# A change to a kernel

A Trainium2 kernel in raw Bass. Each change is traced through the code before it is run; then its result is given, and at the end why.

## The inputs

From the reference program:

~~~python
kernel_name = 'mk_flamingo_gated_d1_seqx_r4_7b7fe6'
~~~

The reference program's inputs, by name, type and shape:

~~~text
x: float32 [2, 1024, 256]
ctx_768: float32 [2, 154, 192]
g_xattn: float32 [1]
g_ffn: float32 [1]
L0_xattn_Wq: float32 [256, 1024]
L0_xattn_Wk: float32 [192, 1024]
L0_xattn_Wv: float32 [192, 1024]
L0_xattn_Wo: float32 [1024, 256]
L0_xattn_bo: float32 [256]
L0_ffn_ln_gamma: float32 [256]
L0_ffn_ln_beta: float32 [256]
L0_ffn_router_w: float32 [8, 256]
L0_ffn_gate_up_w: float32 [8, 1024, 256]
L0_ffn_down_w: float32 [8, 256, 512]
~~~

## The kernel

This version passes the check below. Parts that the changes do not touch are left out, as marked.

~~~python
from contextlib import ExitStack
import concourse.bass as bass
from concourse import mybir
ALU = mybir.AluOpType
ACT = mybir.ActivationFunctionType
F32 = mybir.dt.float32
F32R = mybir.dt.float32r
BF16 = mybir.dt.bfloat16
I32 = mybir.dt.int32
U32 = mybir.dt.uint32
U16 = mybir.dt.uint16
AX_X = mybir.AxisListType.X
P = 128
LN_EPS = 1e-5
ROUTER_EPS = 1e-8
CLAMP = 10000.0
def at_least(eng, sem, value):
    if not isinstance(value, int) or value > 0:
        eng.wait_ge(sem, value)
def pick(buf, t):
# ... lines 21 to 26 stand in the diff
    INNER = Wq.shape[1]
    DH = 64
    H = INNER // DH
    E = rwT.shape[1]
    FF2 = guT.shape[2]
    FF = FF2 // 2
    N = B * SEQ
    NT = N // P
    CK = CD // 2
    KD = D // P
    KF = FF // P
    HQ = 4
    UPT = H // HQ
    TPI, GPI = 4, 2
    UPI = UPT * TPI
    NI = NT // TPI
# ... lines 43 to 47 left out
    NBLK = -(-PW // P)
    LASTB = PW - (NBLK - 1) * P
    pieces = [(b, j) for b in range(NBLK) for j in range(HQ) if j * NKB < min((b + 1) * P, PW) and (j + 1) * NKB > b * P]
    blk_cols = [[k for k, pc in enumerate(pieces) if pc[0] == b] for b in range(NBLK)]
    VC = len(pieces) * DH
    REG = N + P
# ... lines 54 to 59 stand in the diff
        def sem(name):
            return ctx.enter_context(nc.semaphore(name))
# ... lines 62 to 91 stand in the diff
            wq_hi = asb("wq_hi", [P, KD, INNER], F32R)
            wq_lo = asb("wq_lo", [P, KD, INNER], F32R)
            wo_hi = asb("wo_hi", [P, INNER // P, D], F32R)
            wo_lo = asb("wo_lo", [P, INNER // P, D], F32R)
            k_hi = asb("k_hi", [P, H // 2, B, 2 * NKB], F32R)
# ... lines 97 to 100 left out
            xn = asb("xn", [P, 2, 2, D])
            xT_hi = asb("xT_hi", [P, KD, GT], F32R)
            xT_lo = asb("xT_lo", [P, KD, GT], F32R)
            with ExitStack() as early:
                wk = early.enter_context(nc.sbuf_tensor("wk", [CK, 2, INNER], F32))
                wq_raw = early.enter_context(nc.sbuf_tensor("wq_raw", [P, KD, INNER], F32))
            q_hi, q_lo = [None, None], [None, None]
# ... lines 108 to 113 stand in the diff
            rsum = asb("rsum", [P, H // 2])
            pT = [asb(f"pT{n}", [P, NBLK, P]) for n in range(2)]
            o_sb = asb("o_sb", [P, INNER])
            oT_hi = asb("oT_hi", [P, INNER // P, P], F32R)
            oT_lo = asb("oT_lo", [P, INNER // P, P], F32R)
# ... lines 119 to 126 left out
            lg = asb("lg", [P, TPI, E]); lmax = asb("lmax", [P, TPI]); lsh = asb("lsh", [P, TPI, E]); ex = asb("ex", [P, TPI, E])
            esum = asb("esum", [P, TPI]); erec = asb("erec", [P, TPI]); pr = [asb(f"pr{n}", [P, TPI, E]) for n in range(2)]
            gate = asb("gate", [P, 2, TPI]); pick1 = asb("pick1", [P, 2, TPI, E]); top = asb("top", [P, TPI, E]); topm = asb("topm", [P, TPI])
            chosen = asb("chosen", [P, TPI, E], BF16)
# ... lines 131 to 139 stand in the diff
            FIRST_BANK = [0, 1, 0, 1, 0]
            TURN, LOGIT, COUNT = 11, 12, 14
            LG0 = 2 * P
            def tile_at(i, n):
# ... lines 144 to 146 left out
            def _(sp):
                for b in range(B):
                    sp.dma_start(ctx_pad[:, b, :, P:P + NKB], ctxT[b].rearrange("(c p) k -> p c k", p=CK)).then_inc(s["ctx_in"], 16)
                sp.dma_start(wk[:, :, :], Wk.rearrange("(c p) n -> p c n", p=CK)).then_inc(s["wk_in"], 16)
                for n in (0, 2, 1, 3):
                    sp.dma_start(x1[:, 4 * n:4 * n + 4, :], x.rearrange("b (t p) d -> p (b t) d", p=P)[:, 4 * n:4 * n + 4, :]).then_inc(s["x_in"][n], 16)
                    if n == 0:
                        sp.dma_start(wq_raw[:, :, :], Wq.rearrange("(c p) n -> p c n", p=P)).then_inc(s["wq_in"], 16)
                        sp.dma_start(wv[:, :, :], Wv.rearrange("(c p) n -> p c n", p=CK)).then_inc(s["wv_in"], 16)
                for dst, src in ((gx, g_x), (gf, g_f), (bo_b, bo), (gamma_b, gamma), (beta_b, beta)):
                    sp.dma_start(dst[:, :], src.partition_broadcast(P)).then_inc(s["small_in"], 16)
                sp.dma_start(rw[:, :, :], rwT.rearrange("(c p) e -> p c e", p=P)).then_inc(s["small_in"], 16)
                sp.dma_start(wo_raw[:, :, :], Wo.rearrange("(c p) n -> p c n", p=P)).then_inc(s["wo_in"], 16)
                sp.wait_ge(s["zero"], 1)
                sp.dma_start(queue[DUMMY:DUMMY + P, :], zrow[:, :]).then_inc(s["zero_q"], 16)
                sp.dma_start(out[N:N + P, :], zrow[:, 0:D]).then_inc(s["zero_q"], 16)
                with sp.Fori(0, NI) as i:
                    sp.wait_ge(s["out0"], i + 1)
                    for b in range(B):
                        dst = out[bass.ds((b * (SEQ // P) + 2 * i) * P, 2 * P), :].rearrange("(t p) d -> p t d", p=P)
# ... lines 167 to 172 stand in the diff
                nc.gpsimd.memset(ctx_pad[:, :, :, P + NKB:], 0.0).then_inc(s["const"], 1)
                nc.gpsimd.memset(ident[:, :], 0.0)
                nc.gpsimd.memset(before[:, :], 1.0)
                nc.gpsimd.memset(ones[:, :], 1.0)
# ... lines 177 to 182 left out
                nc.gpsimd.drain()
                nc.gpsimd.affine_select(out=ident[:, :], in_=ident[:, :], compare_op=ALU.not_equal, fill=1.0,
                                        base=0, pattern=[[-1, P]], channel_multiplier=1)
                nc.gpsimd.affine_select(out=before[:, :], in_=before[:, :], compare_op=ALU.is_gt, fill=0.0,
# ... lines 187 to 193 stand in the diff
                    nc.gpsimd.tensor_tensor(vare[:, par, :], mv[:, par, :, 1], eps[:, 0:2], ALU.add)
                    nc.gpsimd.drain()
                    nc.gpsimd.tensor_tensor(rstd[:, par, :], vare[:, par, :], neg_half[:, 0:2], ALU.pow).then_inc(s["xrstd"], 1)
                rstd_step(0, 0)
                rstd_step(0, 1)
                pool.wait_ge(s["wq_in"], 16)
                for c in range(KD):
                    nc.gpsimd.tensor_copy(wq_hi[:, c, :], wq_raw[:, c, :]).then_inc(s["wq_hi"], 1)
                    pool.wait_ge(s["wq_hi"], c + 1)
                    nc.gpsimd.tensor_tensor(wq_lo[:, c, :], wq_raw[:, c, :], wq_hi[:, c, :].bitcast(F32), ALU.subtract).then_inc(s["wq_lo"], 1)
                pool.wait_ge(s["tanh"], 1)
                nc.gpsimd.tensor_scalar(bo_b[:, :], bo_b[:, :], tgx[:, 0:1], None, ALU.mult)
                nc.gpsimd.drain()
                def add_bias(i, gl):
                    pool.wait_ge(s["xn"], GPI * i + gl + 1)
# ... lines 209 to 211 left out
                    last.then_inc(s["xres"], 1)
# ... lines 213 to 215 left out
                for c in range(4):
                    part = slice(2 * c, 2 * c + 2)
                    nc.gpsimd.tensor_copy(wo_hi[:, part, :], wo_raw[:, part, :]).then_inc(s["wo_split"], 1)
                    pool.wait_ge(s["wo_split"], 2 * c + 1)
                    nc.gpsimd.tensor_tensor(wo_lo[:, part, :], wo_raw[:, part, :], wo_hi[:, part, :].bitcast(F32), ALU.subtract).then_inc(s["wo_split"], 1)
                def route_rstd(i, k):
                    pool.wait_ge(s[("stat1", "stat2")[k]], i)
                    nc.gpsimd.tensor_tensor(vare_b[:, k, :], mv_b[:, k, :, 1], eps[:, 0:TPI], ALU.add)
                    nc.gpsimd.drain()
                    nc.gpsimd.tensor_tensor(rstd_b[:, k, :], vare_b[:, k, :], neg_half[:, 0:TPI], ALU.pow).then_inc(s[("rs1", "rs2")[k]], 1)
# ... lines 226 to 281 left out
            def _(pe):
# ... lines 283 to 292 left out
                def group_job(g, par, k, banks, free):
                    at = M_BANK[banks[k]]
# ... lines 295 to 316 left out
                def scores(i, u):
                    par, w = (u // 8) % 2, u % 8
                    for hf in range(2):
# ... lines 320 to 323 left out
                        tok = ((u // UPT) % 2) * P
# ... lines 325 to 331 left out
                def transpose_probs(i, u):
# ... lines 333 to 336 left out
                    for b in range(NBLK):
                        rows = P if b < NBLK - 1 else LASTB
                        dst = (TA if b < 3 else TB)[0:rows, (b % 3) * P:(b % 3 + 1) * P]
# ... lines 340 to 343 left out
                def attend(i, u, waits=False):
# ... lines 345 to 351 left out
                    at = O_BANK[(u % UPT) // 2]
                    col0 = (u % 2) * HQ * DH
                    g = u % UPT
                    for b in range(NBLK):
                        rows = P if b < NBLK - 1 else LASTB
# ... lines 357 to 363 left out
                def transpose_out(i, u):
                    half = (u % UPT) // 2
# ... lines 366 to 418 left out
                def slot(i, u):
# ... lines 420 to 436 left out
                    if w in JOB_SLOT and not (last and u >= 8):
                        k = JOB_SLOT[w]
                        def free():
# ... lines 440 to 466 left out
                for b in range(B):
                    for m in range(len(pieces) // 2):
                        at = bank[2 + n % 4]
                        if n >= 4:
                            pe.wait_ge(s["vdone"], n - 3)
                        for a in range(2):
                            blk, j = pieces[2 * m + a]
                            lo = P + blk * P - j * NKB
# ... lines 475 to 498 left out
            def _(act):
# ... lines 500 to 502 left out
                for m in range(H // 2):
                    act.wait_ge(s["kp"], m + 1)
                    for a in range(2):
                        half = slice(a * DH, (a + 1) * DH)
# ... lines 507 to 509 left out
                def high_part(g, k, banks, par):
                    act.wait_ge(s["proj"][k], g + 1)
                    at = M_BANK[banks[k]]
# ... lines 513 to 529 left out
                def transposed_out(i, u):
                    half = (u % UPT) // 2
# ... lines 532 to 539 left out
                def slot(i, u):
                    first = isinstance(i, int) and i == 0
                    last = isinstance(i, int) and i == NI - 1
                    if not first and u == TURN + 1:
                        turned_features(i)
                    if not first and u == LOGIT + 2:
                        router_exp(i)
                    ahead = exps(i, u + 2) if not (last and u + 2 >= UPI) else iter(())
                    next(ahead, None)
                    act.wait_ge(s["ptA"], UPI * i + u + 1)
                    nc.scalar.copy(pT[u % 2][:, 0:3, :].rearrange("p b t -> p (b t)"), TA[:, 0:3 * P]).then_inc(s["ptA_sb"], 1)
                    if u % 2 == 0 and not (first and u < UPT):
                        transposed_out(i, u)
                    next(ahead, None)
                    w, g = u % 8, GPI * i + u // 8 + 1
                    if w in JOB_SLOT and not (last and u >= 8):
                        high_part(g, JOB_SLOT[w], JOB_BANK, (u // 8 + 1) % 2)
# ... lines 557 to 565 left out
                        slot(i, u)
                for u in range(UPI):
                    slot(NI - 1, u)
                transposed_out(NI, 0)
# ... lines 570 to 575 stand in the diff
                def then(ins):
                    v.drain()
                    return ins
                for k in (k_hi, k_lo):
                    nc.vector.memset(k[DH:P, :, :, 0:NKB].bitcast(F32), 0.0)
                    last = nc.vector.memset(k[0:DH, :, :, NKB:2 * NKB].bitcast(F32), 0.0)
                last.then_inc(s["k_zero"], 1)
                def token_stats(i, gl):
# ... lines 584 to 586 left out
                    nc.vector.drain()
                    for j in range(2):
                        last = nc.vector.bn_aggr(mv[:, par, j, :], stat6[:, par, j, :])
                    last.then_inc(s["xstat"], 1)
                def normalise(i, gl):
                    par = gl % 2
                    dve.wait_ge(s["xrstd"], GPI * i + gl + 1)
# ... lines 594 to 596 left out
                    last.then_inc(s["xn"], 1)
                def low_part(g, k, banks, par):
                    dve.wait_ge(s["proj_hi"][k], g + 1)
                    at = M_BANK[banks[k]]
# ... lines 601 to 615 left out
                def scale_out(i, u):
                    half = (u % UPT) // 2
# ... lines 618 to 626 left out
                def transposed_out(i, u):
                    half = (u % UPT) // 2
                    part = slice(4 * half, 4 * half + 4)
# ... lines 630 to 676 left out
                    v.tensor_copy(xfT[:, 4:8, :].rearrange("p c t -> p (c t)"), TB[:, :]).then_inc(s["xfT_sb"][1], 1)
# ... lines 678 to 730 left out
                def slot(i, u):
                    first = isinstance(i, int) and i == 0
                    last = isinstance(i, int) and i == NI - 1
                    if not first:
                        route_step_early(i, u)
                    ahead = maxima(i, u + 2) if not (last and u + 2 >= UPI) else iter(())
                    next(ahead, None)
                    if u % 2 == 1 and not (first and u < 2):
                        scale_out(i, u - 2)
                    dve.wait_ge(s["ptB"], UPI * i + u + 1)
                    nc.vector.tensor_copy(pT[u % 2][:, 3:5, :].rearrange("p b t -> p (b t)"), TB[:, 0:2 * P]).then_inc(s["ptB_sb"], 1)
                    if u % 2 == 0 and not (first and u < UPT):
                        transposed_out(i, u)
                    next(ahead, None)
                    w, g = u % 8, GPI * i + u // 8 + 1
                    if w in JOB_SLOT and not (last and u >= 8):
                        low_part(g, JOB_SLOT[w], JOB_BANK, (u // 8 + 1) % 2)
                    if w % UPT == UPT - 1 and not (first and u < UPT):
                        add_residual(i, u)
                        if u == 3:
                            block_stats(i, TPI - 1)
                        else:
                            block_stats(i + 1, u // UPT - 1)
                    if w == 3 and not last:
                        token_stats(i + 1, u // 8)
                    if w == 6 and not last:
                        normalise(i + 1, u // 8)
                    if not first:
                        route_step(i, u)
                        route_step_late(i, u)
# ... lines 761 to 765 left out
                for m in range(H // 2):
                    dve.wait_ge(s["k_hi"], m + 1)
                    for a in range(2):
                        half, keys = slice(a * DH, (a + 1) * DH), slice(a * NKB, (a + 1) * NKB)
# ... lines 770 to 779 left out
                for b in range(B):
                    for m in range(len(pieces) // 2):
                        dve.wait_ge(s["vp"], n + 1)
                        nc.vector.tensor_copy(vdiag[:, b, :, 2 * m * DH:(2 * m + 2) * DH],
                                              bank[2 + n % 4][:, :].rearrange("p (g c) -> p g c", g=H // HQ)).then_inc(s["vdone"], 1)
                        n += 1
                nc.vector.drain()
                nc.vector.memset(TB[96:P, P:2 * P], 0.0).then_inc(s["vdone"], 1)
                for n in range(4):
                    dve.wait_ge(s["x_in"][n], 16)
# ... lines 790 to 811 left out
                v.drain()
                dve.wait_ge(s["zero"], 1)
                then(v.tensor_tensor(padf[:, :], base_cnt[:, :], region0[:, 0, :], ALU.add))
                then(v.tensor_scalar(padf[:, :], padf[:, :], lane[:, 0:1], None, ALU.add))
                v.tensor_copy(pad[:, :], padf[:, :]).then_inc(s["pads"], 1)
# ... lines 817 to 1015 stand in the diff
    import numpy as _np
    import concourse.bacc as _bacc
    from concourse import mybir as _mybir
    from concourse.bass_utils import run_bass_kernel_spmd as _run
# ... lines 1020 to 1024 left out
    B, SEQ, D = laid['x'].shape
# ... lines 1026 to 1035 left out
~~~

## The check

Each version is built for the chip and then run in the instruction-level simulator with its race detector on. The run must end, and the outputs must be finite and agree with the reference within bounds. A version can fail by a data race, a semaphore race, a deadlock, NaN or inf, wrong values, a read of memory that it has not written, or a refusal by the build. The simulator fills memory that was never written with NaN and refuses most reads of bytes that still belong to an earlier tile. The race detector takes semaphore waits and drains, with what follows from them, as order. Queue order serves between TensorE's matmuls and transposes, except in the row-tile case below; on another engine it does not order a compute instruction's write after an earlier compute instruction's read, whatever the distance. It also counts as data races, when nothing orders them, two engines on one PSUM bank and 32-partition quadrant, reads included; two matmuls from different row tiles of one tiling mode into one bank and quadrant; and two Pool instructions in which different Q7 cores both read or both write the same 16 partitions, the cores being counted from each operand's start partition. A wait on an engine's compute instruction covers its earlier compute instructions. Most reads of SBUF or PSUM bytes last written under another tensor's name are refused, padding included.

## Change 1, to the kernel above

~~~diff
--- before.py
+++ after.py
@@ -21,6 +21,10 @@
     if isinstance(t, int):
         return buf[:, t, :]
     return buf[:, bass.ds(t, 1), :].rearrange("p a d -> p (a d)")
+def pick_cols(buf, t, col, n):
+    if isinstance(t, int):
+        return buf[:, t, col:col + n]
+    return buf[:, bass.ds(t, 1), col:col + n].rearrange("p a d -> p (a d)")
 def gated_xattn_moe(nc, x, ctxT, g_x, g_f, Wq, Wk, Wv, Wo, bo, gamma, beta, rwT, guT, dnT, out):
     B, SEQ, D = x.shape
     CD, NKB = ctxT.shape[1], ctxT.shape[2]
@@ -54,6 +58,12 @@
     MT = (2 * N - E) // P + E
     DUMMY = E * REG
     RW = D + 1
+    RT = 2 * N // P // E
+    LOOPS = MT // RT
+    WCOLS = KD * FF2 + KF * D
+    WCH = 4
+    CHUNK = WCOLS // WCH
+    FIRST_CHUNKS = [(), (), (0, 1), (2, 3)]
     with ExitStack() as ctx:
         def sb(name, shape, dt=F32):
             return ctx.enter_context(nc.sbuf_tensor(name, shape, dt))
@@ -62,30 +72,51 @@
         bank = [ctx.enter_context(nc.psum_tensor(f"bank{n}", [P, 512], F32)) for n in range(8)]
         S_BANK, TA, TB, O_BANK, M_BANK = bank[0:2], bank[2], bank[3], bank[4:6], bank[6:8]
         queue = nc.dram_tensor("expert_queue", [E * REG + P, RW], F32)
-        ident = sb("ident", [P, P])
-        before = sb("before", [P, P], BF16)
-        ones = sb("ones", [P, P], BF16)
-        neg_half = sb("neg_half", [P, 8])
-        eps = sb("eps", [P, 8])
-        tie_rank = sb("tie_rank", [P, TPI, E])
-        region0 = sb("region0", [P, TPI, E])
-        token_no = sb("token_no", [P, NT], I32)
-        gx = sb("gx", [P, 1]); gf = sb("gf", [P, 1])
-        tgx = sb("tgx", [P, 1]); tgf = sb("tgf", [P, 1])
-        bo_b = sb("bo_b", [P, D]); gamma_b = sb("gamma_b", [P, D]); beta_b = sb("beta_b", [P, D])
-        rw = sb("rw", [P, KD, E])
-        table = sb("table", [P, 2, MT], U16)
-        x1 = sb("x1", [P, NT, D])
-        base_cnt = sb("base_cnt", [P, E])
         s = {}
         for name in ("const ctx_in wk_in wv_in wq_in wo_in small_in ffn_in tanh wq_hi wq_lo kp k_hi k_lo vp vdone "
                      "stat1 rs1 stat2 rs2 xin out0 out0_q xf0 xf xfT_ps logits lg_read lsh ex chosen pos_ps row_sb rows_q "
-                     "k_zero zero pads table zero_q wo_split "
+                     "k_zero zero pads order zero_q wo_split "
                      "ptA ptB ptA_sb ptB_sb pv y y_sb "
-                     "xstat xrstd xn xres").split():
+                     "xstat xrstd xn xres "
+                     "w_in w_hi w_lo eT_ps eT_hi eT_lo e_gate e_silu e_up e_hid e_hT_ps e_hT_hi e_hT_lo e_y e_ysb e_tok e_idx e_add").split():
             s[name] = sem("s_" + name)
-        for name, n in dict(xfT_sb=2, ot_hi=2, x_in=4, scores=2, smax=2, exp=2, o_sb=2, ot_ps=2, ot_sb=2, proj=5, proj_hi=5, proj_sb=5).items():
+        for name, n in dict(xq_in=2, xfT_sb=2, ot_hi=2, x_in=4, scores=2, smax=2, exp=2, o_sb=2, ot_ps=2, ot_sb=2, proj=5, proj_hi=5, proj_sb=5).items():
             s[name] = [sem(f"s_{name}{k}") for k in range(n)]
+        ident = sb("ident", [P, P])
+        gx = sb("gx", [P, 1]); gf = sb("gf", [P, 1])
+        tgx = sb("tgx", [P, 1]); tgf = sb("tgf", [P, 1])
+        table = sb("table", [P, 2, MT], U16)
+        order = sb("order", [P, E], U16)
+        with ExitStack() as fctx:
+            def fsb(name, shape, dt=F32):
+                return fctx.enter_context(nc.sbuf_tensor(name, shape, dt))
+            with ExitStack() as early:
+                w_raw = early.enter_context(nc.sbuf_tensor("w_raw", [P, E, WCOLS], F32))
+            w_lo = fsb("w_lo", [P, E, WCOLS], F32R)
+            w_hi = fsb("w_hi", [P, E, WCOLS], F32R)
+            xq = [fsb(f"xq{n}", [P, RW]) for n in range(2)]
+            tok = [fsb(f"tok{n}", [P, 1], U32) for n in range(2)]
+            to_row = fsb("to_row", [P, 1], U32); no_offset = fsb("no_offset", [P, 1], U32)
+            xqT_hi = fsb("xqT_hi", [P, KD, P], F32R)
+            xqT_lo = fsb("xqT_lo", [P, KD, P], F32R)
+            hid = [fsb(f"hid{n}", [P, FF]) for n in range(2)]
+            hidT_hi = fsb("hidT_hi", [P, KF, P], F32R)
+            hidT_lo = fsb("hidT_lo", [P, KF, P], F32R)
+            yq = [fsb(f"yq{n}", [P, D]) for n in range(2)]
+        G_BANK, U_BANK, XT_BANK, HT_BANK, Y_BANK = bank[0:2], bank[2:4], bank[4], bank[5], bank[6:8]
+        def load_weights(sp, rank):
+            e = sp.value_load(order[0:1, rank:rank + 1] if isinstance(rank, int) else order[0:1, bass.ds(rank, 1)], min_val=0, max_val=E - 1)
+            for src, col, n in ((guT, 0, KD * FF2), (dnT, KD * FF2, KF * D)):
+                w = src[bass.ds(e, 1)].rearrange("a (c p) f -> p (a c) f", p=P)
+                dst = pick_cols(w_raw, rank, col, n)
+                sp.dma_start(dst.rearrange("p (c f) -> p c f", f=src.shape[2]), w).then_inc(s["w_in"], 16)
+        def split_high(act, rank, chunk):
+            act.wait_ge(s["w_in"], 32 * (rank + 1))
+            nc.scalar.copy(pick_cols(w_hi, rank, chunk * CHUNK, CHUNK), pick_cols(w_lo, rank, chunk * CHUNK, CHUNK).bitcast(F32)).then_inc(s["w_hi"], 1)
+        def split_low(dve, rank, chunk):
+            dve.wait_ge(s["w_hi"], WCH * rank + chunk + 1)
+            nc.vector.tensor_tensor(pick_cols(w_lo, rank, chunk * CHUNK, CHUNK), pick_cols(w_lo, rank, chunk * CHUNK, CHUNK).bitcast(F32),
+                                    pick_cols(w_hi, rank, chunk * CHUNK, CHUNK).bitcast(F32), ALU.subtract).then_inc(s["w_lo"], 1)
         with ExitStack() as actx:
             def asb(name, shape, dt=F32):
                 return actx.enter_context(nc.sbuf_tensor(name, shape, dt))
@@ -108,6 +139,17 @@
             for n in (1, 0):
                 q_hi[n] = asb(f"q_hi{n}", [P, H // 2, GT], F32R)
                 q_lo[n] = asb(f"q_lo{n}", [P, H // 2, GT], F32R)
+            before = asb("before", [P, P], BF16)
+            ones = asb("ones", [P, P], BF16)
+            neg_half = asb("neg_half", [P, 8])
+            eps = asb("eps", [P, 8])
+            tie_rank = asb("tie_rank", [P, TPI, E])
+            region0 = asb("region0", [P, TPI, E])
+            token_no = asb("token_no", [P, NT], I32)
+            bo_b = asb("bo_b", [P, D]); gamma_b = asb("gamma_b", [P, D]); beta_b = asb("beta_b", [P, D])
+            rw = asb("rw", [P, KD, E])
+            x1 = asb("x1", [P, NT, D])
+            base_cnt = asb("base_cnt", [P, E])
             nmax = asb("nmax", [P, 4, HQ])
             probs = [asb(f"probs{n}", [P, PW]) for n in range(4)]
             psum_row = asb("psum_row", [P, 2, H])
@@ -131,9 +173,11 @@
             pos = asb("pos", [P, TPI, E]); posm = asb("posm", [P, 2, TPI, E]); rowf = asb("rowf", [P, 2, TPI]); row = asb("row", [P, 2, TPI], U32)
             rows = asb("rows", [P, 2, TPI, RW])
             padf = asb("padf", [P, E]); pad = asb("pad", [P, E], U32); lane = asb("lane", [P, 1]); zrow = asb("zrow", [P, RW])
-            cnt1 = asb("cnt1", [P, E]); cnti = asb("cnti", [P, E], I32); tiles = asb("tiles", [P, E]); cum = asb("cum", [P, E]); one8 = asb("one8", [P, E])
-            slot_no = asb("slot_no", [P, MT]); past = asb("past", [P, MT, E]); pastt = asb("pastt", [P, MT, E])
-            ej = asb("ej", [P, MT]); sj = asb("sj", [P, MT]); rj = asb("rj", [P, MT])
+            cnt1 = asb("cnt1", [P, E]); cnti = asb("cnti", [P, E], I32); tiles = asb("tiles", [P, E]); key = asb("key", [P, E])
+            rank_e = asb("rank_e", [P, E]); order_f = asb("order_f", [P, E]); start = asb("start", [P, E]); end = asb("end", [P, E])
+            expert_no = asb("expert_no", [P, E]); ahead_of = asb("ahead_of", [P, E, E]); at_rank = asb("at_rank", [P, E, E])
+            slot_no = asb("slot_no", [P, MT]); past = asb("past", [P, MT, E]); within = asb("within", [P, MT, E])
+            rank_j = asb("rank_j", [P, MT]); row_j = asb("row_j", [P, MT]); none_left = asb("none_left", [P, MT])
             block = actx.enter_context(nc.Block())
             JOB_SLOT = {0: 0, 1: 1, 2: 2, 4: 3, 5: 4}
             JOB_BANK = [0, 1, 0, 0, 1]
@@ -167,6 +211,12 @@
                         sp.dma_start(dst, out0[:, 2 * b:2 * b + 2, :]).then_inc(s["out0_q"], 16)
                 sp.wait_ge(s["out0_q"], 32 * NI)
                 sp.wait_ge(s["zero_q"], 32)
+                sp.wait_ge(s["order"], 1)
+                sp.wait_ge(s["pos_ps"], NI)
+                for rank in range(2):
+                    if rank > 0:
+                        sp.wait_ge(s["w_in"], 32 * rank)
+                    load_weights(sp, rank)
             @block.gpsimd
             def _(pool):
                 nc.gpsimd.memset(ctx_pad[:, :, :, 0:P], 0.0)
@@ -187,7 +237,7 @@
                                         base=0, pattern=[[1, P]], channel_multiplier=-1).then_inc(s["const"], 1)
                 nc.gpsimd.iota(lane[:, :], [[0, 1]], base=0, channel_multiplier=1, allow_small_or_imprecise_dtypes=True)
                 nc.gpsimd.iota(slot_no[:, :], [[1, MT]], base=0, channel_multiplier=0, allow_small_or_imprecise_dtypes=True)
-                nc.gpsimd.memset(one8[:, :], 1.0)
+                nc.gpsimd.iota(expert_no[:, :], [[1, E]], base=0, channel_multiplier=0, allow_small_or_imprecise_dtypes=True)
                 def rstd_step(i, par):
                     g = GPI * i + par
                     pool.wait_ge(s["xstat"], g + 1)
@@ -570,6 +620,8 @@
                 transposed_out(NI, 2)
                 turned_features(NI)
                 router_exp(NI)
+                for n in range(WCH):
+                    split_high(act, 0, n)
             @block.vector
             def _(dve):
                 v = nc.vector
@@ -817,199 +869,246 @@
                 then(v.tensor_scalar(cnt1[:, :], base_cnt[:, :], float(P - 1), None, ALU.add))
                 then(v.tensor_copy(cnti[:, :], cnt1[:, :]))
                 then(v.tensor_scalar(cnti[:, :], cnti[:, :], P.bit_length() - 1, None, ALU.logical_shift_right))
-                then(v.tensor_copy(tiles[:, :], cnti[:, :]))
-                then(v.tensor_tensor_scan(cum[:, :], one8[:, :], tiles[:, :], 0.0, ALU.mult, ALU.add))
+                then(v.tensor_scalar(tiles[:, :], cnti[:, :], 1, None, ALU.max))
+                then(v.scalar_tensor_tensor(key[:, :], tiles[:, :], float(E), expert_no[:, :], ALU.mult, ALU.subtract))
+                by_expert = [P, E, E]
+                then(v.tensor_tensor(ahead_of[:, :, :], key[:, :].unsqueeze(1).to_broadcast(by_expert), key[:, :].unsqueeze(2).to_broadcast(by_expert), ALU.is_gt))
+                then(v.tensor_reduce(rank_e[:, :], ahead_of[:, :, :], AX_X, ALU.add))
+                then(v.tensor_tensor(at_rank[:, :, :], expert_no[:, :].unsqueeze(2).to_broadcast(by_expert), rank_e[:, :].unsqueeze(1).to_broadcast(by_expert), ALU.is_equal))
+                then(v.tensor_tensor(at_rank[:, :, :], at_rank[:, :, :], expert_no[:, :].unsqueeze(1).to_broadcast(by_expert), ALU.mult))
+                then(v.tensor_reduce(order_f[:, :], at_rank[:, :, :], AX_X, ALU.add))
+                v.tensor_copy(order[:, :], order_f[:, :]).then_inc(s["order"], 1)
+                then(v.tensor_tensor(ahead_of[:, :, :], ahead_of[:, :, :], tiles[:, :].unsqueeze(1).to_broadcast(by_expert), ALU.mult))
+                then(v.tensor_reduce(start[:, :], ahead_of[:, :, :], AX_X, ALU.add))
+                then(v.tensor_tensor(end[:, :], start[:, :], tiles[:, :], ALU.add))
                 by_slot = [P, MT, E]
-                then(v.tensor_tensor(past[:, :, :], slot_no[:, :].unsqueeze(2).to_broadcast(by_slot), cum[:, :].unsqueeze(1).to_broadcast(by_slot), ALU.is_ge))
-                then(v.tensor_reduce(ej[:, :], past[:, :, :], AX_X, ALU.add))
-                then(v.tensor_tensor(pastt[:, :, :], past[:, :, :], tiles[:, :].unsqueeze(1).to_broadcast(by_slot), ALU.mult))
-                then(v.tensor_reduce(sj[:, :], pastt[:, :, :], AX_X, ALU.add))
-                then(v.tensor_tensor(rj[:, :], slot_no[:, :], sj[:, :], ALU.subtract))
-                then(v.scalar_tensor_tensor(rj[:, :], ej[:, :], float(REG // P), rj[:, :], ALU.mult, ALU.add))
-                then(v.tensor_scalar(rj[:, :], rj[:, :], float(DUMMY // P), None, ALU.min))
-                then(v.tensor_scalar(ej[:, :], ej[:, :], float(E - 1), None, ALU.min))
-                v.tensor_copy(table[:, 0, :], ej[:, :])
-                v.tensor_copy(table[:, 1, :], rj[:, :]).then_inc(s["table"], 1)
-        with ExitStack() as fctx:
-            def fsb(name, shape, dt=F32):
-                return fctx.enter_context(nc.sbuf_tensor(name, shape, dt))
-            gu_w = fsb("gu_w", [P, E * KD, FF2])
-            dn_w = fsb("dn_w", [P, E * KF, D])
-            xq = [fsb(f"xq{n}", [P, RW]) for n in range(2)]
-            tok = [fsb(f"tok{n}", [P, 1], U32) for n in range(2)]
-            to_row = fsb("to_row", [P, 1], U32); no_offset = fsb("no_offset", [P, 1], U32)
-            xqT = [fsb(f"xqT{n}", [P, KD, P]) for n in range(2)]
-            act_g = [fsb(f"act_g{n}", [P, FF]) for n in range(2)]
-            hid = [fsb(f"hid{n}", [P, FF]) for n in range(2)]
-            hidT = fsb("hidT", [P, KF, P])
-            yq = [fsb(f"yq{n}", [P, D]) for n in range(2)]
-            for name in "guw_in dnw_in eT_ps eT_sb e_gate e_silu e_up e_hid e_hT_ps e_hT_sb e_y e_ysb e_tok e_idx".split():
-                s[name] = sem("s_" + name)
-            s["xq_in"] = [sem(f"s_xq_in{n}") for n in range(2)]
-            s["e_add"] = sem("s_e_add")
-            G_BANK, U_BANK, XT_BANK, HT_BANK, Y_BANK = bank[0:2], bank[2:4], bank[4], bank[5], bank[6]
-            LOOPS = (MT - 1) // 2
-            block = fctx.enter_context(nc.Block())
-            @block.sync
-            def _(sp):
-                for e in range(E):
-                    sp.dma_start(gu_w[:, e * KD:(e + 1) * KD, :], guT[e].rearrange("(c p) f -> p c f", p=P)).then_inc(s["guw_in"], 16)
-                    sp.dma_start(dn_w[:, e * KF:(e + 1) * KF, :], dnT[e].rearrange("(c p) d -> p c d", p=P)).then_inc(s["dnw_in"], 16)
-                def load(i, p, free=True):
-                    j = 2 * i + p
-                    r = sp.value_load(table[0:1, 1, bass.ds(j, 1)] if not isinstance(j, int) else table[0:1, 1, j:j + 1], min_val=0, max_val=DUMMY // P)
-                    if free:
-                        sp.wait_ge(s["eT_ps"], j - 1)
-                        sp.wait_ge(s["e_tok"], j - 1)
-                    sp.dma_start(xq[p][:, :], queue[bass.ds(r * P, P), :]).then_inc(s["xq_in"][p], 16)
-                load(0, 0, False)
-                load(0, 1, False)
-                with sp.Fori(1, LOOPS) as i:
-                    for p in range(2):
-                        load(i, p)
-                load(LOOPS, 0)
-            @block.gpsimd
-            def _(pool):
-                def tokens(i, p):
-                    j = 2 * i + p
-                    pool.wait_ge(s["xq_in"][p], 16 * (i + 1))
-                    at_least(pool, s["e_idx"], j - 1)
-                    nc.gpsimd.tensor_tensor(tok[p][:, :], xq[p][:, D:RW].bitcast(U32), no_offset[:, :], ALU.add).then_inc(s["e_tok"], 1)
-                def scatter_add(i, p):
-                    j = 2 * i + p
-                    pool.wait_ge(s["e_ysb"], j + 1)
-                    pool.wait_ge(s["e_tok"], j + 1)
-                    at_least(pool, s["e_add"], 16 * j)
-                    nc.gpsimd.tensor_tensor(to_row[:, :], tok[p][:, :], no_offset[:, :], ALU.add).then_inc(s["e_idx"], 1)
-                    nc.gpsimd.drain()
-                    nc.gpsimd.indirect_dma_start(out[:, :], bass.IndirectOffsetOnAxis(to_row[:, 0:1], 0), yq[p][:, :], None,
-                                                 compute_op=ALU.add).then_inc(s["e_add"], 16)
-                nc.gpsimd.memset(no_offset[:, :], 0)
+                slots = slot_no[:, :].unsqueeze(2).to_broadcast(by_slot)
+                v.tensor_tensor(past[:, :, :], slots, end[:, :].unsqueeze(1).to_broadcast(by_slot), ALU.is_ge)
+                then(v.tensor_tensor(within[:, :, :], slots, start[:, :].unsqueeze(1).to_broadcast(by_slot), ALU.is_ge))
+                v.tensor_reduce(rank_j[:, :], past[:, :, :], AX_X, ALU.add)
+                then(v.tensor_tensor(within[:, :, :], within[:, :, :], past[:, :, :], ALU.subtract))
+                then(v.scalar_tensor_tensor(start[:, :], expert_no[:, :], -float(REG // P), start[:, :], ALU.mult, ALU.add))
+                then(v.tensor_tensor(past[:, :, :], slots, start[:, :].unsqueeze(1).to_broadcast(by_slot), ALU.subtract))
+                then(v.tensor_tensor(past[:, :, :], past[:, :, :], within[:, :, :], ALU.mult))
+                then(v.tensor_reduce(row_j[:, :], past[:, :, :], AX_X, ALU.add))
+                then(v.tensor_scalar(none_left[:, :], rank_j[:, :], float(E), float(DUMMY // P), ALU.is_ge, ALU.mult))
+                then(v.tensor_tensor(row_j[:, :], row_j[:, :], none_left[:, :], ALU.add))
+                then(v.tensor_scalar(rank_j[:, :], rank_j[:, :], float(E - 1), None, ALU.min))
+                v.tensor_copy(table[:, 0, :], rank_j[:, :])
+                v.tensor_copy(table[:, 1, :], row_j[:, :])
+                for n in range(WCH):
+                    split_low(dve, 0, n)
+        block = ctx.enter_context(nc.Block())
+        @block.sync
+        def _(sp):
+            def load(i, p, free=True):
+                j = RT * i + p
+                r = sp.value_load(table[0:1, 1, bass.ds(j, 1)] if not isinstance(j, int) else table[0:1, 1, j:j + 1], min_val=0, max_val=DUMMY // P)
+                if free:
+                    sp.wait_ge(s["eT_ps"], j - 1)
+                    sp.wait_ge(s["e_tok"], j - 1)
+                sp.dma_start(xq[p % 2][:, :], queue[bass.ds(r * P, P), :]).then_inc(s["xq_in"][p % 2], 16)
+            def slot(i, p):
+                load(i + (p + 2) // RT, (p + 2) % RT)
+                if p == 1:
+                    sp.wait_ge(s["w_in"], 32 * (i + 2))
+                    load_weights(sp, i + 2)
+            load(0, 0, False)
+            load(0, 1, False)
+            for p in range(RT):
+                slot(0, p)
+            with sp.Fori(1, E - 2) as i:
+                for p in range(RT):
+                    slot(i, p)
+            with sp.Fori(E - 2, LOOPS) as i:
+                for p in range(RT):
+                    load(i + (p + 2) // RT, (p + 2) % RT)
+            for j in range(RT * LOOPS + 2, MT):
+                load(*divmod(j, RT))
+        @block.gpsimd
+        def _(pool):
+            def tokens(i, p):
+                j = RT * i + p
+                pool.wait_ge(s["xq_in"][p % 2], 16 * ((RT // 2) * i + p // 2 + 1))
+                at_least(pool, s["e_idx"], j - 1)
+                nc.gpsimd.tensor_tensor(tok[p % 2][:, :], xq[p % 2][:, D:RW].bitcast(U32), no_offset[:, :], ALU.add).then_inc(s["e_tok"], 1)
+            def scatter_add(i, p):
+                j = RT * i + p
+                pool.wait_ge(s["e_ysb"], j + 1)
+                pool.wait_ge(s["e_tok"], j + 1)
+                at_least(pool, s["e_add"], 16 * j)
+                nc.gpsimd.tensor_tensor(to_row[:, :], tok[p % 2][:, :], no_offset[:, :], ALU.add).then_inc(s["e_idx"], 1)
                 nc.gpsimd.drain()
-                tokens(0, 0)
-                tokens(0, 1)
-                scatter_add(0, 0)
-                with pool.Fori(1, LOOPS) as i:
-                    tokens(i, 0)
-                    scatter_add(i - 1, 1)
-                    tokens(i, 1)
-                    scatter_add(i, 0)
-                tokens(LOOPS, 0)
-                scatter_add(LOOPS - 1, 1)
-                scatter_add(LOOPS, 0)
-                pool.wait_ge(s["e_add"], 16 * MT)
-            @block.tensor
-            def _(pe):
-                pe.wait_ge(s["guw_in"], 16 * E)
-                pe.wait_ge(s["dnw_in"], 16 * E)
-                def transpose_rows(i, p):
-                    j = 2 * i + p
-                    pe.wait_ge(s["xq_in"][p], 16 * (i + 1))
-                    at_least(pe, s["eT_sb"], j)
-                    for c in range(KD):
-                        last = nc.tensor.transpose(XT_BANK[:, c * P:(c + 1) * P], xq[p][:, c * P:(c + 1) * P], ident[:, :])
-                    last.then_inc(s["eT_ps"], 1)
-                def expert_of(j):
-                    return pe.value_load(table[0:1, 0, bass.ds(j, 1)] if not isinstance(j, int) else table[0:1, 0, j:j + 1], min_val=0, max_val=E - 1)
-                def up(i, p, e, half, at, done, free):
-                    j = 2 * i + p
-                    pe.wait_ge(s["eT_sb"], j + 1)
-                    at_least(pe, s[free], j - 1)
-                    for c in range(KD):
-                        w = gu_w[:, bass.ds(e * KD + c, 1), half * FF:(half + 1) * FF].rearrange("p a f -> p (a f)")
-                        last = nc.tensor.matmul(at[p][:, :], xqT[p][:, c, :], w, start=(c == 0), stop=(c == KD - 1))
-                    last.then_inc(s[done], 1)
-                def transpose_hidden(i, p):
-                    j = 2 * i + p
-                    pe.wait_ge(s["e_hid"], j + 1)
-                    at_least(pe, s["e_hT_sb"], j)
-                    for c in range(KF):
-                        last = nc.tensor.transpose(HT_BANK[:, c * P:(c + 1) * P], hid[p][:, c * P:(c + 1) * P], ident[:, :])
-                    last.then_inc(s["e_hT_ps"], 1)
-                def down(i, p, e):
-                    j = 2 * i + p
-                    pe.wait_ge(s["e_hT_sb"], j + 1)
-                    at_least(pe, s["e_ysb"], j)
-                    for c in range(KF):
-                        w = dn_w[:, bass.ds(e * KF + c, 1), :].rearrange("p a d -> p (a d)")
-                        last = nc.tensor.matmul(Y_BANK[:, 0:D], hidT[:, c, :], w, start=(c == 0), stop=(c == KF - 1))
-                    last.then_inc(s["e_y"], 1)
-                def slot(i, p, more=True):
-                    e = expert_of(2 * i + p)
-                    before_it = (i - 1 + p, 1 - p)
-                    behind = not (isinstance(i, int) and i == 0 and p == 0)
-                    if more:
-                        transpose_rows(i + p, 1 - p)
-                    up(i, p, e, 0, G_BANK, "e_gate", "e_silu")
-                    if behind:
-                        transpose_hidden(*before_it)
-                    up(i, p, e, 1, U_BANK, "e_up", "e_hid")
-                    if behind:
-                        down(*before_it, expert_of(2 * i + p - 1))
-                transpose_rows(0, 0)
-                slot(0, 0)
-                slot(0, 1)
-                with pe.Fori(1, LOOPS) as i:
-                    slot(i, 0)
-                    slot(i, 1)
-                slot(LOOPS, 0, more=False)
-                transpose_hidden(LOOPS, 0)
-                down(LOOPS, 0, expert_of(2 * LOOPS))
-            @block.scalar
-            def _(act):
-                def rows_T(i, p):
-                    j = 2 * i + p
-                    act.wait_ge(s["eT_ps"], j + 1)
-                    nc.scalar.copy(xqT[p][:, :, :].rearrange("p c t -> p (c t)"), XT_BANK[:, 0:KD * P]).then_inc(s["eT_sb"], 1)
-                def silu(i, p):
-                    j = 2 * i + p
-                    act.wait_ge(s["e_gate"], j + 1)
-                    at_least(act, s["e_hid"], j - 1)
-                    nc.scalar.activation(act_g[p][:, :], G_BANK[p][:, :], ACT.Silu).then_inc(s["e_silu"], 1)
-                def scaled(i, p):
-                    j = 2 * i + p
-                    act.wait_ge(s["e_y"], j + 1)
-                    at_least(act, s["e_add"], 16 * (j - 1))
-                    nc.scalar.activation(yq[p][:, :], Y_BANK[:, 0:D], ACT.Copy, scale=tgf[:, 0:1]).then_inc(s["e_ysb"], 1)
-                rows_T(0, 0)
-                rows_T(0, 1)
-                silu(0, 0)
-                rows_T(1, 0)
-                silu(0, 1)
-                scaled(0, 0)
-                with act.Fori(1, LOOPS) as i:
-                    rows_T(i, 1)
-                    silu(i, 0)
-                    scaled(i - 1, 1)
-                    rows_T(i + 1, 0)
-                    silu(i, 1)
-                    scaled(i, 0)
-                silu(LOOPS, 0)
-                scaled(LOOPS - 1, 1)
-                scaled(LOOPS, 0)
-            @block.vector
-            def _(dve):
-                def gated(i, p):
-                    j = 2 * i + p
-                    dve.wait_ge(s["e_silu"], j + 1)
-                    dve.wait_ge(s["e_up"], j + 1)
-                    nc.vector.tensor_tensor(hid[p][:, :], act_g[p][:, :], U_BANK[p][:, :], ALU.mult).then_inc(s["e_hid"], 1)
-                def hidden_T(i, p):
-                    j = 2 * i + p
-                    dve.wait_ge(s["e_hT_ps"], j + 1)
-                    at_least(dve, s["e_y"], j)
-                    nc.vector.tensor_copy(hidT[:, :, :].rearrange("p c t -> p (c t)"), HT_BANK[:, :]).then_inc(s["e_hT_sb"], 1)
-                gated(0, 0)
-                hidden_T(0, 0)
-                gated(0, 1)
-                with dve.Fori(1, LOOPS) as i:
-                    hidden_T(i - 1, 1)
-                    gated(i, 0)
-                    hidden_T(i, 0)
-                    gated(i, 1)
-                hidden_T(LOOPS - 1, 1)
-                gated(LOOPS, 0)
-                hidden_T(LOOPS, 0)
+                nc.gpsimd.indirect_dma_start(out[:, :], bass.IndirectOffsetOnAxis(to_row[:, 0:1], 0), yq[p % 2][:, :], None,
+                                             compute_op=ALU.add).then_inc(s["e_add"], 16)
+            def slot(i, p):
+                if not (isinstance(i, int) and RT * i + p + 1 >= MT):
+                    tokens(i + (p + 1) // RT, (p + 1) % RT)
+                scatter_add(i, p)
+            nc.gpsimd.memset(no_offset[:, :], 0)
+            nc.gpsimd.drain()
+            tokens(0, 0)
+            for p in range(RT):
+                slot(0, p)
+            with pool.Fori(1, LOOPS) as i:
+                for p in range(RT):
+                    slot(i, p)
+            for j in range(RT * LOOPS, MT):
+                slot(*divmod(j, RT))
+            pool.wait_ge(s["e_add"], 16 * MT)
+        @block.tensor
+        def _(pe):
+            def transpose_rows(i, p):
+                j = RT * i + p
+                pe.wait_ge(s["xq_in"][p % 2], 16 * ((RT // 2) * i + p // 2 + 1))
+                at_least(pe, s["eT_lo"], j)
+                for c in range(KD):
+                    last = nc.tensor.transpose(XT_BANK[:, c * P:(c + 1) * P], xq[p % 2][:, c * P:(c + 1) * P], ident[:, :])
+                last.then_inc(s["eT_ps"], 1)
+            def rank_of(i, p):
+                j = RT * i + p
+                return pe.value_load(table[0:1, 0, bass.ds(j, 1)] if not isinstance(j, int) else table[0:1, 0, j:j + 1], min_val=0, max_val=E - 1)
+            def weights(part, rank, col, n):
+                return part[:, bass.ds(rank, 1), col:col + n].rearrange("p a f -> p (a f)")
+            def up(i, p, rank, half, at, done, free):
+                j = RT * i + p
+                pe.wait_ge(s["eT_lo"], j + 1)
+                at_least(pe, s[free], j - 1)
+                n = 0
+                for c in range(KD):
+                    for rows, w in ((xqT_hi, w_hi), (xqT_lo, w_hi), (xqT_hi, w_lo)):
+                        last = nc.tensor.matmul(at[p % 2][:, :], rows[:, c, :], weights(w, rank, c * FF2 + half * FF, FF),
+                                                start=(n == 0), stop=(n == 3 * KD - 1))
+                        n += 1
+                last.then_inc(s[done], 1)
+            def transpose_hidden(i, p):
+                j = RT * i + p
+                pe.wait_ge(s["e_hid"], j + 1)
+                at_least(pe, s["e_hT_lo"], j)
+                for c in range(KF):
+                    last = nc.tensor.transpose(HT_BANK[:, c * P:(c + 1) * P], hid[p % 2][:, c * P:(c + 1) * P], ident[:, :])
+                last.then_inc(s["e_hT_ps"], 1)
+            def down(i, p, rank):
+                j = RT * i + p
+                pe.wait_ge(s["e_hT_lo"], j + 1)
+                at_least(pe, s["e_ysb"], j - 1)
+                n = 0
+                for c in range(KF):
+                    for h, w in ((hidT_hi, w_hi), (hidT_lo, w_hi), (hidT_hi, w_lo)):
+                        last = nc.tensor.matmul(Y_BANK[p % 2][:, 0:D], h[:, c, :], weights(w, rank, KD * FF2 + c * D, D),
+                                                start=(n == 0), stop=(n == 3 * KF - 1))
+                        n += 1
+                last.then_inc(s["e_y"], 1)
+            def slot(i, p, behind=True, more=True, new_rank=True):
+                rank = rank_of(i, p)
+                tile_before = (i - 1, RT - 1) if p == 0 else (i, p - 1)
+                if p == 0 and new_rank:
+                    pe.wait_ge(s["w_lo"], WCH * (i + 1))
+                if more:
+                    transpose_rows(i + (p + 1) // RT, (p + 1) % RT)
+                if behind:
+                    transpose_hidden(*tile_before)
+                up(i, p, rank, 0, G_BANK, "e_gate", "e_silu")
+                up(i, p, rank, 1, U_BANK, "e_up", "e_hid")
+                if behind:
+                    down(*tile_before, rank_of(*tile_before))
+            transpose_rows(0, 0)
+            for p in range(RT):
+                slot(0, p, behind=(p > 0))
+            with pe.Fori(1, E) as i:
+                for p in range(RT):
+                    slot(i, p)
+            with pe.Fori(E, LOOPS) as i:
+                for p in range(RT):
+                    slot(i, p, new_rank=False)
+            for j in range(RT * LOOPS, MT):
+                slot(*divmod(j, RT), new_rank=False, more=(j < MT - 1))
+            last_tile = divmod(MT - 1, RT)
+            transpose_hidden(*last_tile)
+            down(*last_tile, rank_of(*last_tile))
+        @block.scalar
+        def _(act):
+            def rows_T(i, p):
+                j = RT * i + p
+                act.wait_ge(s["eT_ps"], j + 1)
+                at_least(act, s["e_up"], j)
+                nc.scalar.copy(xqT_hi[:, :, :].rearrange("p c t -> p (c t)"), XT_BANK[:, 0:KD * P]).then_inc(s["eT_hi"], 1)
+            def silu(i, p):
+                j = RT * i + p
+                act.wait_ge(s["e_gate"], j + 1)
+                at_least(act, s["e_hT_ps"], j - 1)
+                nc.scalar.activation(hid[p % 2][:, :], G_BANK[p % 2][:, :], ACT.Silu).then_inc(s["e_silu"], 1)
+            def hidden_T(i, p):
+                j = RT * i + p
+                act.wait_ge(s["e_hT_ps"], j + 1)
+                at_least(act, s["e_y"], j)
+                nc.scalar.copy(hidT_hi[:, :, :].rearrange("p c t -> p (c t)"), HT_BANK[:, :]).then_inc(s["e_hT_hi"], 1)
+            def scaled(i, p):
+                j = RT * i + p
+                act.wait_ge(s["e_y"], j + 1)
+                at_least(act, s["e_add"], 16 * (j - 1))
+                nc.scalar.activation(yq[p % 2][:, :], Y_BANK[p % 2][:, 0:D], ACT.Copy, scale=tgf[:, 0:1]).then_inc(s["e_ysb"], 1)
+            def slot(i, p, chunks=(), behind=True, more=True):
+                tile_before = (i - 1, RT - 1) if p == 0 else (i, p - 1)
+                if behind:
+                    hidden_T(*tile_before)
+                for n in chunks:
+                    split_high(act, i + 1, n)
+                silu(i, p)
+                if more:
+                    rows_T(i + (p + 1) // RT, (p + 1) % RT)
+                if behind:
+                    scaled(*tile_before)
+            rows_T(0, 0)
+            for p in range(RT):
+                slot(0, p, FIRST_CHUNKS[p], behind=(p > 0))
+            with act.Fori(1, E - 1) as i:
+                for p in range(RT):
+                    slot(i, p, (p,))
+            with act.Fori(E - 1, LOOPS) as i:
+                for p in range(RT):
+                    slot(i, p)
+            for j in range(RT * LOOPS, MT):
+                slot(*divmod(j, RT), more=(j < MT - 1))
+            hidden_T(*divmod(MT - 1, RT))
+            scaled(*divmod(MT - 1, RT))
+        @block.vector
+        def _(dve):
+            def rows_T(i, p):
+                j = RT * i + p
+                dve.wait_ge(s["eT_hi"], j + 1)
+                nc.vector.tensor_tensor(xqT_lo[:, :, :].rearrange("p c t -> p (c t)"), XT_BANK[:, 0:KD * P],
+                                        xqT_hi[:, :, :].rearrange("p c t -> p (c t)").bitcast(F32), ALU.subtract).then_inc(s["eT_lo"], 1)
+            def gated(i, p):
+                j = RT * i + p
+                dve.wait_ge(s["e_silu"], j + 1)
+                dve.wait_ge(s["e_up"], j + 1)
+                nc.vector.tensor_tensor(hid[p % 2][:, :], hid[p % 2][:, :], U_BANK[p % 2][:, :], ALU.mult).then_inc(s["e_hid"], 1)
+            def hidden_T(i, p):
+                j = RT * i + p
+                dve.wait_ge(s["e_hT_hi"], j + 1)
+                nc.vector.tensor_tensor(hidT_lo[:, :, :].rearrange("p c t -> p (c t)"), HT_BANK[:, :],
+                                        hidT_hi[:, :, :].rearrange("p c t -> p (c t)").bitcast(F32), ALU.subtract).then_inc(s["e_hT_lo"], 1)
+            def slot(i, p, chunks=(), behind=True, more=True):
+                if behind:
+                    hidden_T(*((i - 1, RT - 1) if p == 0 else (i, p - 1)))
+                for n in chunks:
+                    split_low(dve, i + 1, n)
+                gated(i, p)
+                if more:
+                    rows_T(i + (p + 1) // RT, (p + 1) % RT)
+            rows_T(0, 0)
+            for p in range(RT):
+                slot(0, p, FIRST_CHUNKS[p], behind=(p > 0))
+            with dve.Fori(1, E - 1) as i:
+                for p in range(RT):
+                    slot(i, p, (p,))
+            with dve.Fori(E - 1, LOOPS) as i:
+                for p in range(RT):
+                    slot(i, p)
+            for j in range(RT * LOOPS, MT):
+                slot(*divmod(j, RT), more=(j < MT - 1))
+            hidden_T(*divmod(MT - 1, RT))
 _INS = ['x', 'ctxT', 'g_xattn', 'g_ffn', 'L0_xattn_Wq', 'L0_xattn_Wk', 'L0_xattn_Wv', 'L0_xattn_Wo', 'L0_xattn_bo',
         'L0_ffn_ln_gamma', 'L0_ffn_ln_beta', 'router_wT', 'gate_up_wT', 'down_wT']
 def kernel(**inputs):
~~~

### Trace

1. Hunks in order.
- Lines 21-26: adds `pick_cols`, a column slice of one middle index.
- Lines 54-59: adds `RT`, `LOOPS`, `WCOLS`, `WCH = 4`, `CHUNK`, `FIRST_CHUNKS`.
- Lines 62-91: semaphores reorganised (`w_in`, `w_hi`, `w_lo`, `order`, `eT_hi/lo`, `e_hT_hi/lo`); `order` added. A `fctx` scope declares `w_raw` (inside `early`), then `w_lo`, `w_hi`, `xq`, `tok`, `xqT_*`, `hid`, `hidT_*`, `yq`, and closes before the attention scope. `Y_BANK` becomes `bank[6:8]`. Adds `load_weights`, `split_high`, `split_low`.
- Lines 108-113: constants, `x1`, `base_cnt` move into `actx`.
- Lines 131-139: new ranking buffers.
- Lines 167-172: SP loads ranks 0 and 1 at the end of the attention block.
- Lines 187-193: `expert_no` iota replaces `one8`.
- Lines 570-575: ACT runs `split_high(act, 0, n)`.
- Lines 817-1015: experts ranked by tile count, DVE runs `split_low(dve, 0, n)`, FFN block rewritten with hi/lo matmuls.

2. Constants. SP loads `x` in four groups of 4 tiles, so NT = 16, N = 2048, NI = 4. `XT_BANK[:, 0:KD * P]` with `xfT[:, 4:8, :]` does not fix D directly; `Y_BANK[:, 0:D]` forces D ≤ 512. `HT_BANK[:, :]` copied into `hidT` of KF·128 columns gives KF = 4, FF = 512, FF2 = 1024. The removed `one8` suggests E = 8, so RT = 32 // 8 = 4, matching `FIRST_CHUNKS` and `(p,)` chunks. MT = (4096 − 8)//128 + 8 = 39, LOOPS = 9, tail j = 36..38. For D = 256: KD = 2, WCOLS = 2048 + 1024 = 3072, 96 KiB per weight tensor, 192 KiB for two. For D = 512, WCOLS = 6144 and one tensor is 192 KiB, so two could not fit; D = 256 is the workable reading. `xfT[:, 4:8, :]` then holds 4 tiles × 2 chunks, which agrees.

3. Space. `w_lo` + `w_hi` = 196608 bytes. `xq` 2 × 1028, `tok`/`to_row`/`no_offset` 16, `xqT` 2 × 1024, `hid` 2 × 2048, `hidT` 2 × 2048, `yq` 2 × 1024: 14360. Persistent: `ident` 512, four scalars 16, `table` 156, `order` 16: 700. Total 211668 bytes before padding. The Trainium skill, "SBUF — State Buffer", gives about 208 KiB = 212992 usable. Margin about 1,200 bytes; alignment padding is not printed. It fits on the printed sizes.

4. Who writes the weights, under which name? The only DMA is `dst = pick_cols(w_raw, rank, col, n)` followed by `sp.dma_start(dst.rearrange(...), w).then_inc(s["w_in"], 16)`. The tensor written is `w_raw`. `w_raw` is released when `early` closes, and `w_lo` of equal size is declared next, so the two are meant to share addresses.

5. First read. `split_high` executes `act.wait_ge(s["w_in"], 32 * (rank + 1))` and then `nc.scalar.copy(pick_cols(w_hi, ...), pick_cols(w_lo, rank, chunk * CHUNK, CHUNK).bitcast(F32))`. For rank 0, chunk 0 it reads `w_lo[:, 0, 0:768]`. The wait at 32 orders it after both DMAs, and SP holds rank 1 behind `sp.wait_ge(s["w_in"], 32 * rank)`, so only rank 0's increments reach 32. Ordering closes. The name does not: no instruction has written `w_lo` yet. Its first writer is `split_low`, which waits `w_hi >= 1`, after this copy. If `w_lo` aliases `w_raw`, the bytes were last written as `w_raw`, and the check refuses most reads of bytes last written under another tensor's name, this copy's likely among them. If it does not alias, the bytes were never written as `w_lo` either. `.bitcast(F32)` changes the dtype, not the tensor. Both branches end in a refused read.

6. Does the passing code alias similarly? `wk` and `wq_raw` sit in an `early` scope but are written by DMA and read under their own names (`tensor_copy(wq_hi[:, c, :], wq_raw[:, c, :])`). That gives no cover for step 5.

7. An earlier fault: does the rank 0 DMA race attention buffers? `w_raw` rank 0 covers 12 KiB at the start of the freed region, rank 1 the next 12 KiB, overlapping `wq_hi`, `wq_lo` (8 KiB each, INNER = 1024) and `wo_hi`. SP waits `out0_q >= 32 * NI`, `order >= 1` and `pos_ps >= NI`. `order` comes from DVE after all its attention work; `pos_ps` is a PE increment whose position is left out. PE's reads of `wq_*` and `wo_*` feed projections whose results DVE consumed before `order`, so those reads are covered through DVE's waits. The `w_hi` rank 0 write at offset 96 KiB lands on attention buffers whose layout is partly left out; Pool's scatter of `rows` and pads may still be reading, and those lines are not printed. That write belongs to the same instruction as the read in step 5.

8. Rank arithmetic on DVE. `tiles` takes `max(cnti, 1)` from I32 into F32. `key = tiles·8 − e` is unique per expert. `ahead_of[a, b] = key[b] > key[a]`, so `rank_e` counts experts ahead. `expert_no` comes from Pool; DVE's `dve.wait_ge(s["zero"], 1)` covers it as it did `slot_no`. `v.tensor_copy(order, order_f)` has no drain but touches nothing the next instruction writes. `past` and `within` are drained together; `tensor_reduce(rank_j, past)` is drained by the following `then` before `past` is rewritten. The two `table` copies are ordered to the FFN block by the block boundary. `sp.value_load(order...)` follows `wait_ge(s["order"], 1)`.

9. Weight pipeline counts. SP loop i loads rank i + 2 for i = 0..5, ranks 2..7, each behind `w_in >= 32 * (i + 2)`. ACT splits rank i + 1 for i = 0..6. PE waits `w_lo >= 4 * (i + 1)` at p = 0 for i = 0..7, final 32, and DVE produces 4 + 7·4 = 32. Slot j uses rank ≤ j // 4 only if the top ranks hold enough tiles: with descending order and at least 32 tiles total, the first r ranks hold at least 4r tiles. This holds. A wait `w_in >= 32 * (rank + 1)` by ACT is met by one DMA pair since SP serialises pairs.

10. FFN block waits. `xqT_hi` is single-buffered: `rows_T(j)` waits `e_up >= j`, the last reader. `xqT_lo` follows via `eT_hi`. `hid[p % 2]` silu waits `e_hT_ps >= j − 1`. `Y_BANK[p % 2]` waits `e_ysb >= j − 1`. XT and HT bank reads by ACT then DVE are chained by `eT_hi` and `e_hT_hi`. PE slot j starts `transpose_rows(j + 1)` waiting `eT_lo >= j + 1`, which needs `rows_T(j)` from slot j − 1, needing `e_up >= j`, given in PE slot j − 1. No cycle. `xq_in` for j = 38: i = 9, p = 2, 16·(18 + 1 + 1) = 320, twenty even loads; consistent.

11. Build legality. A register offset on `w_hi`, an F32R ACT output in SBUF; the Trainium skill does not say it is refused. F32R outputs of ACT and Pool appear in attention. Space is tight but within the limit per step 3.

12. Weighing. The read of `w_lo` at the first `split_high(act, 0, 0)`, of bytes last written as `w_raw`, is certain on every schedule and comes at the end of the attention block, before any FFN work. A race on aliased attention buffers is possible but unshown; a space refusal is possible through padding. The forecast is a refused read of memory belonging to another tensor.

Verdict before the run: it reads memory that it has not written, or goes out of bounds (chance of passing: 10 in 100).

### Result

The version read memory that it had not written, or went out of bounds.

~~~text
RuntimeError: Attempt to read data for sbuf tensor w_lo (id: 14) accessed memory that's potentially conflicting with
  - w_raw (line 94, 
~~~

## Trying a fix

Step 5 found it: the message's w_lo is the source of the copy in split_high, and w_raw, the name it calls conflicting, is the tensor the DMA writes. The message is cut after "line 94,". The subtract in split_low repeats the slip, so both must read w_raw.

~~~diff
--- before.py
+++ after.py
@@ -113,8 +113,8 @@
         def split_high(act, rank, chunk):
             act.wait_ge(s["w_in"], 32 * (rank + 1))
-            nc.scalar.copy(pick_cols(w_hi, rank, chunk * CHUNK, CHUNK), pick_cols(w_lo, rank, chunk * CHUNK, CHUNK).bitcast(F32)).then_inc(s["w_hi"], 1)
+            nc.scalar.copy(pick_cols(w_hi, rank, chunk * CHUNK, CHUNK), pick_cols(w_raw, rank, chunk * CHUNK, CHUNK)).then_inc(s["w_hi"], 1)
         def split_low(dve, rank, chunk):
             dve.wait_ge(s["w_hi"], WCH * rank + chunk + 1)
-            nc.vector.tensor_tensor(pick_cols(w_lo, rank, chunk * CHUNK, CHUNK), pick_cols(w_lo, rank, chunk * CHUNK, CHUNK).bitcast(F32),
+            nc.vector.tensor_tensor(pick_cols(w_lo, rank, chunk * CHUNK, CHUNK), pick_cols(w_raw, rank, chunk * CHUNK, CHUNK),
                                     pick_cols(w_hi, rank, chunk * CHUNK, CHUNK).bitcast(F32), ALU.subtract).then_inc(s["w_lo"], 1)
         with ExitStack() as actx:
~~~

Both reads now name the tensor that the DMA wrote, and w_lo takes over each chunk only in the subtract, at the same offsets, after the w_hi wait. PE then reads w_lo under its own name. No size or count changes. The remaining risk is a hidden race of the early weight loads, or of the w_hi write, with attention buffers whose last uses are left out; that seems less likely than a pass. Chance of passing: 82 in 100.

The patched version was refused by the build.

~~~text
DOES NOT COMPILE: (TensorTensor: I-4272)Source Kernel "kernel:"File "kernel.py",line 118 [INTERNAL_ERROR] [NCC_IBIR228] State buffer allocation failed: total size of tensors that need to be allocated in state buffer to execute I-4272 exceeds state buffer per-partition capacity.
Total accessed bytes per partition: 294920
Tensor details:
w_raw: 98304 Bytes per Partition and total of: 12582912 Bytes in SB
w_hi: 98304 Bytes per Partition and total of: 12582912 Bytes in SB
w_lo: 98304 Bytes per Partition and total of: 12582912 Bytes in SB
SB partition size: 229376
[cut]
~~~

### A second try, on top of the first

The first try's cause stands, as the message no longer names a refused read, but its patch fell short: it put three full weight tensors into one instruction. I-4272 is a TensorTensor, the subtract in split_low. It names w_raw, w_hi and w_lo at 98304 bytes each, 294912 together; the message reports 294920, above its limit of 229376. The build adds the names without crediting that w_lo lies on w_raw. The copy in split_high names only two of them, 196608 bytes. At these sizes a repair has to name at most two of the three in every instruction and still read each byte under the name that last wrote it. So DVE subtracts w_hi from w_raw in place, drains, and copies the difference into w_lo. The DMA keeps its F32 target, and w_lo keeps an F32R writer for the matmuls.

~~~diff
--- before.py
+++ after.py
@@ -116,6 +116,8 @@
         def split_low(dve, rank, chunk):
             dve.wait_ge(s["w_hi"], WCH * rank + chunk + 1)
-            nc.vector.tensor_tensor(pick_cols(w_lo, rank, chunk * CHUNK, CHUNK), pick_cols(w_raw, rank, chunk * CHUNK, CHUNK),
-                                    pick_cols(w_hi, rank, chunk * CHUNK, CHUNK).bitcast(F32), ALU.subtract).then_inc(s["w_lo"], 1)
+            nc.vector.tensor_tensor(pick_cols(w_raw, rank, chunk * CHUNK, CHUNK), pick_cols(w_raw, rank, chunk * CHUNK, CHUNK),
+                                    pick_cols(w_hi, rank, chunk * CHUNK, CHUNK).bitcast(F32), ALU.subtract)
+            nc.vector.drain()
+            nc.vector.tensor_copy(pick_cols(w_lo, rank, chunk * CHUNK, CHUNK), pick_cols(w_raw, rank, chunk * CHUNK, CHUNK)).then_inc(s["w_lo"], 1)
         with ExitStack() as actx:
             def asb(name, shape, dt=F32):
~~~

Each instruction now names two weight tensors, 196608 bytes, below 229376. The w_hi wait puts the in-place subtract after ACT's read of the chunk, and the drain orders the copy. The copy's source and destination coincide exactly, so no element is overwritten before its own read. The w_lo count stays one per chunk. Left are the aliasing copy's treatment by the check and a hidden race with attention buffers; a pass is likelier. Chance of passing: 76 in 100.

The patched version passed the check.

The patched version passes, so the new names and the two-tensor limit hold together; it was not run on a chip. The second try argues from "the message no longer names a refused read", but that build refusal came before any simulation, so only the last run bears the cause out. The patch only quiets the check: with `w_raw` and `w_lo` at one address, the same bytes are read and the same values end up in `w_lo`. For each chunk it adds a drain and a second DVE instruction.

## Why change 1 failed

The rule comes from the check as described: most reads of bytes last written under another tensor's name are refused, and this copy's was. The attention code was protected by keeping to it: `wq_raw` is written and read under its own name.

A second rule showed in the first try's build: the tensors that one instruction names are counted at full size, each on its own, even where two share bytes. The subtract as changed named two weight tensors and so stayed under it. The first try added a third; the original had no such fault.

If the two equal-sized tensors start at the same address, the copy reads the loaded weights and only the checker objects. The Trainium skill, "DMA: Bandwidth & Descriptors", says the full completion count means the data has landed, and the read waits for that count. This was not run on a chip.

The trace in hindsight. Steps 4 and 5 decided it. Step 2 has a slip that changes nothing else: the slice `xfT[:, 4:8, :]` holds four blocks, copied from the 512 columns of `TB`, not the eight of 4 tiles × 2 chunks.

The runs settle several doubts. The first message shows that the aliasing branch of step 5 is the real one. The first run had already got past the build with the space total of step 3 and the operands of step 11. The sizes in the build's later message agree with step 2: 98304 bytes are 8 × 3072 elements of 4 bytes.

The race that step 7 left open is answered by the pass: the patched version has the same weight layout and the same early loads, and no race was reported. The trace did not weigh a limit on what one instruction names, which mattered only once the repair named a third tensor.

Steps 7, 8 and 11 rested on left-out lines: the `pos_ps` and `zero` increments and ACT's F32R outputs in attention.

To carry over. When a staging tensor is freed so that a later tensor takes its bytes, check that each read uses the name of the last writer of those bytes. A `.bitcast` changes the dtype, not the name. Then add up the full sizes of the tensors that each instruction names, since the build counts aliases separately.
